# A change to a kernel

A Trainium2 kernel in raw Bass. Each change is traced through the code before it is run; then its result is given, and at the end why.

## The inputs

From the reference program:

~~~python
kernel_name = 'mk_adaln_attn_ffn_d1_seqx_r4_aaa5e3'
~~~

The reference program's inputs, by name, type and shape:

~~~text
x: float32 [64, 64, 256]
cond_64: float32 [64, 64]
fside_16xSxS_0: float32 [16, 64, 64]
mask_BxS_bk0: bool [64, 64]
L0_cond_wt: float32 [8, 256]
L0_cond_wg: float32 [8, 64]
L0_cond_w_gate: float32 [8, 256, 128]
L0_cond_w_up: float32 [8, 256, 128]
L0_cond_w_down: float32 [8, 128, 256]
L0_cond_sw_gate: float32 [256, 256]
L0_cond_sw_up: float32 [256, 256]
L0_cond_sw_down: float32 [256, 256]
L0_attn_Wq: float32 [256, 256]
L0_attn_Wk: float32 [256, 256]
L0_attn_Wv: float32 [256, 256]
L0_attn_Wo: float32 [256, 256]
L0_attn_rel_emb: float32 [32, 16]
L0_cond2_g_in: float32 [256]
L0_cond2_null_attn_bias: float32 [16]
L0_cond2_Wq: float32 [256, 1024]
L0_cond2_Wkv: float32 [256, 128]
L0_cond2_Wo: float32 [1024, 256]
L0_cond2_g_out: float32 [256]
L0_ffn_router_w: float32 [64, 256]
L0_ffn_correction_bias: float32 [64]
L0_ffn_up_w: float32 [64, 256, 128]
L0_ffn_down_w: float32 [64, 128, 256]
L0_ffn_shared_up_w: float32 [256, 512]
L0_ffn_shared_down_w: float32 [512, 256]
~~~

## The kernel

This version passes the check below. Parts that the changes do not touch are left out, as marked.

~~~python
import math
from collections import namedtuple
from contextlib import ExitStack
import numpy as np
import concourse.bass as bass
from concourse import mybir
F32 = mybir.dt.float32
F32R = mybir.dt.float32r
U8 = mybir.dt.uint8
ALU = mybir.AluOpType
ACT = mybir.ActivationFunctionType
AX = mybir.AxisListType
P = 128
SEQS, S, D = 64, 64, 256
T = SEQS * S
NT = T // P
BT = 512
NB = T // BT
TPB = BT // P
SPB = BT // S
C = D // P
# ... lines 22 to 27 left out
H2, DH2 = 16, 64
J2 = H2 // 2
KN = S + 1
# ... lines 31 to 65 left out
    def done(self, ins):
        self.k += 1
        ins.then_inc(self.sem, 1)
        self.eng.wait_ge(self.sem, self.base + self.k)
    def close(self):
        assert self.k == self.per, (self.k, self.per)
def wait(eng, sem, value):
    if not (isinstance(value, int) and value <= 0):
        eng.wait_ge(sem, value)
# ... lines 75 to 83 left out
def build(nc, x, xT, condT, cond, bias2, mask, w1gate, w1up, w1down, wtT, wgT,
# ... lines 85 to 87 left out
    with ctx:
# ... lines 89 to 97 left out
        ps = ctx.enter_context(nc.psum_tensor("ps", [P, 8, 512], F32))
# ... lines 99 to 102 left out
        ident = sb("ident", [P, P])
# ... lines 104 to 106 left out
        wq, wk, wv, wo = (wide[:, A1_FREE + i * C * D:A1_FREE + (i + 1) * C * D].rearrange("p (c n) -> p c n", c=C)
# ... lines 108 to 122 left out
        def make_identity(pool, seen, done):
            pool.memset(ident[:], 0.0).then_inc(seen, 1)
            pool.wait_ge(seen, 1)
            pool.affine_select(out=ident[:], in_=ident[:], compare_op=ALU.not_equal, fill=1.0, base=0,
# ... lines 127 to 141 left out
        def router1():
            ph = ExitStack()
            with ph:
# ... lines 145 to 162 left out
                def _(sp):
# ... lines 164 to 172 left out
                    for dst, src in ((wq, wqT), (wk, wkT), (wv, wvT), (wo, woT)):
                        sp.dma_start(dst, src.rearrange("(c p) n -> p c n", p=P)).then_inc(a1_in, 16)
                    sp.wait_ge(rel_sb, len(runs))
                    sp.dma_start(rel_rows.rearrange("q h r -> h q r"),
                                 reld.unsqueeze(1).to_broadcast([H1, S, REL])).then_inc(rel_out, 16)
# ... lines 178 to 194 left out
                def _(pe):
# ... lines 196 to 198 left out
                    def body(b):
# ... lines 200 to 202 left out
                        pe.matmul(ps[:, 0, :], wg[:],
                                  cT[:, bass.ds(b * SPB, SPB)].unsqueeze(2).to_broadcast([P, SPB, S]),
# ... lines 205 to 207 left out
                        for t in range(TPB):
                            last = pe.transpose(ps[:, 1, t * P:(t + 1) * P], lT[:, t * P:(t + 1) * P], ident[:])
# ... lines 210 to 212 left out
                def _(act):
                    def body(b):
# ... lines 215 to 217 left out
                        act.copy(xh[:, :, bass.ds(b * BT, BT)], feat[:, :, bass.ds(b * BT, BT)]).then_inc(xh_ready, 1)
                    turns(act, NB, body)
                    act.wait_ge(w_in[0], 48)
                    act.copy(wh[:, 0, :], wf[:, 0, :]).then_inc(wh_ready, 1)
# ... lines 222 to 224 left out
                def _(dve):
                    dve.wait_ge(rel_in, 16)
                    for lo, hi, bucket in runs:
                        dve.tensor_copy(reld[:, lo:hi], rel[:, bucket:bucket + 1].to_broadcast([H1, hi - lo])
# ... lines 229 to 240 left out
                    dve.tensor_tensor(s1[:], s1[:], stat[:].unsqueeze(2).to_broadcast([P, NT, E1]),
# ... lines 242 to 245 left out
                    st.done(dve.tensor_tensor(s1[:], s1[:], stat[:].unsqueeze(2).to_broadcast([P, NT, E1]), ALU.mult))
# ... lines 247 to 258 left out
                    dve.tensor_tensor(comb1[:, :, 0:E1], s1[:], stat[:].unsqueeze(2).to_broadcast([P, NT, E1]),
                                      ALU.mult)
                    dve.memset(comb1[:, :, E1:N1], 1.0)
        def experts():
# ... lines 263 to 265 left out
            with ph:
# ... lines 267 to 288 left out
                def _(sp):
                    def body(i):
# ... lines 291 to 293 left out
                        for g in range(NBLK // 8 // (TURNS - 1)):
                            sp.dma_start(slots8[bass.ds(i * (NBLK // 8 // (TURNS - 1)) + g, 1)]
                                         .rearrange("o p b d -> p (o b) d"),
                                         pad_row.unsqueeze(1).to_broadcast([P, 8, ROW])).then_inc(padded, 16)
# ... lines 298 to 336 left out
                def _(act):
                    def weights(pair, w):
                        act.wait_ge(w_in[w], (pair + 1) * 48)
                        wait(act, y_ps, (pair * 2 + w - 1) * NB)
                        act.copy(wh[:, w, :], wf[:, w, :]).then_inc(wh_ready, 1)
                    def body(turn, final):
                        for n in range(PER):
# ... lines 344 to 349 left out
                            act.copy(hh[:, n % 2, :], h[:, n % 2, :]).then_inc(hh_ready, 1)
# ... lines 351 to 399 left out
        def attention1(ph, flat, later):
# ... lines 401 to 404 left out
            PAIRS, RG = H1 // 2, 4
# ... lines 406 to 419 left out
            pT = flat[:, 4096:6144].rearrange("p (w j q) -> p w j q", w=2, j=PAIRS)
# ... lines 421 to 423 left out
            oT = part(2 * C * P).rearrange("p (w c q) -> p w c q", w=2, c=C)
            bst = sb("bst", [P, 6])
# ... lines 426 to 430 left out
            pT_ps, pT_sb, o_ps, oT_sb, yo_ps, added, stats, tile_done = (
                sem(n) for n in ("pT_ps", "pT_sb", "o_ps", "oT_sb", "yo_ps", "added", "stats", "tile_done"))
# ... lines 433 to 454 left out
            def gpsimd_program(pool):
# ... lines 456 to 469 left out
                def keys_apart(b, c):
# ... lines 471 to 473 left out
                    pool.tensor_tensor(kpd[:, b % 2, c], kk.unsqueeze(2).to_broadcast([P, SPB, 2, S]),
                                       own2[:].unsqueeze(1).unsqueeze(3).to_broadcast([P, SPB, 2, S]),
                                       ALU.mult).then_inc(kpd_ready, 1)
                def shift(n):
                    q = sc[:, n % TPB]
                    pool.wait_ge(s_max, n + 1)
                    pool.tensor_tensor(q, q, mx[:, n % TPB].unsqueeze(2).to_broadcast([P, H1, S]),
                                       ALU.subtract).then_inc(s_sh, 1)
                def normalize(n):
                    q = sc[:, n % TPB]
                    pool.wait_ge(r_ready, n + 1)
                    pool.tensor_tensor(q, q, rs[:, n % TPB].unsqueeze(2).to_broadcast([P, H1, S]),
# ... lines 486 to 501 left out
            def tensor_program(pe):
                def item(k):
# ... lines 504 to 507 left out
                    elif i < 2:
                        for t in range(TPB):
                            last = pe.transpose(ps[:, 1, t * P:(t + 1) * P],
                                                acc[:, b * TPB + t, i * P:(i + 1) * P], ident[:])
# ... lines 512 to 538 left out
                def transpose_p(n):
                    pe.wait_ge(p_ready, n + 1)
                    wait(pe, pT_sb, n)
                    for j in range(PAIRS):
                        last = pe.transpose(ps[:, 6 + j // 4, (j % 4) * P:(j % 4 + 1) * P],
                                            sc[:, n % TPB, 2 * j:2 * j + 2, :].rearrange("p h k -> p (h k)"),
                                            ident[:])
                    last.then_inc(pT_ps, 1)
                def outputs(n):
                    b, t = n // TPB, n % TPB
                    pe.wait_ge(pT_sb, n + 1)
# ... lines 550 to 552 left out
                    for c in range(C):
                        for s in range(2):
                            for jj in range(4):
                                j = 4 * c + jj
                                last = pe.matmul(ps[32 * jj:32 * (jj + 1), 0, c * P + s * S:c * P + (s + 1) * S],
                                                 vbd[:, b % 2, t, j, s].rearrange("p h d -> p (h d)"),
                                                 pT[:, n % 2, j, s * S:(s + 1) * S], start=True, stop=True)
                    last.then_inc(o_ps, 1)
                def project(n):
                    pe.wait_ge(oT_sb, n + 1)
                    for c in range(C):
                        last = pe.matmul(ps[:, 0, D:2 * D], oT[:, n % 2, c, :], wo[:, c, :],
# ... lines 565 to 593 left out
            def scalar_program(act):
                def item(k):
# ... lines 596 to 604 left out
                    if i == 0:
                        act.copy(hT[:, 0, :], ps[:, 1, :]).then_inc(item_out, 1)
                    elif i < 4:
                        wait(act, kpd_ready, (b - 1) * C + i - 1)
                        act.copy(kT[:, i - 2, :], ps[:, 1, :]).then_inc(item_out, 1)
# ... lines 610 to 613 left out
                    else:
# ... lines 615 to 617 left out
                        for dst, src in value_parts(b, 0):
                            last = act.copy(dst, src)
# ... lines 620 to 623 left out
                def transposed_p(n):
                    act.wait_ge(pT_ps, n + 1)
                    wait(act, o_ps, n - 1)
                    act.copy(pT[:, n % 2].rearrange("p j q -> p (j q)"), ps[:, 6:8, :].rearrange("p a b -> p (a b)")
                             ).then_inc(pT_sb, 1)
                def output(n):
                    act.wait_ge(o_ps, n + 1)
                    wait(act, yo_ps, n - 1)
                    act.copy(oT[:, n % 2].rearrange("p c q -> p (c q)"), ps[:, 0, 0:C * P]).then_inc(oT_sb, 1)
# ... lines 633 to 651 left out
            def vector_program(dve):
# ... lines 653 to 684 left out
                def projected(n):
# ... lines 686 to 691 left out
                    dve.bn_stats(bst[:], acc[:, n, :]).then_inc(stats, 1)
                    dve.wait_ge(stats, n + 1)
                    dve.bn_aggr(mv1[:, n, :], bst[:]).then_inc(tile_done, 1)
# ... lines 695 to 724 left out
        def attention2(ph, flat):
# ... lines 726 to 734 left out
            wq = piece(C * H2 * DH2).rearrange("p (c n) -> p c n", c=C)
            wkv = sb("wkv", [P, C, 2 * DH2])
            wkk = sb("wkk", [P, C, 2, DH2])
            wo = piece(J2 * D).rearrange("p (j n) -> p j n", j=J2)
            gin = sb("gin", [P, C])
            bias = piece(2 * J2 * KN).rearrange("p (h j k) -> p h j k", h=2, j=J2)
            mask8 = sb("mask8", [P, NT, S], U8)
            madd = piece(NT * KN).rearrange("p (t k) -> p t k", t=NT)
            bm = piece(4 * J2 * KN).rearrange("p (w h j k) -> p w h j k", w=2, h=2, j=J2)
            xb = piece(TPB * D).rearrange("p (t d) -> p t d", t=TPB)
            xT_ = piece(C * BT).rearrange("p (c t) -> p c t", c=C)
            q = piece(J2 * BT).rearrange("p (j t) -> p j t", j=J2)
            k = piece(SPB * KN).rearrange("p (s k) -> p s k", s=SPB)
            v = sb("v", [P, SPB, DH2])
# ... lines 749 to 762 left out
            sc = over([2, 2, 4, KN], False)
            mx = sb("mx", [P, 2, 8])
            rs = sb("rs", [P, 2, 8])
            pT = flat[:, 4096:5120].rearrange("p (a j q) -> p a j q", a=2, j=4)
            pn = flat[:, 5120:6144].rearrange("p (a j h k) -> p a j h k", a=2, j=4, h=2)
            vnull, vminus = sb("vnull", [P, 1]), sb("vminus", [1, DH2])
            oT = over([J2, P])
            bst = sb("bst", [P, 6])
# ... lines 771 to 774 left out
            causal, madd_ready, kk_ready, null_ready, vnull_in = (
                sem(n) for n in ("causal", "madd_ready", "kk_ready", "null_ready", "vnull_in"))
# ... lines 777 to 780 left out
            pT_ps, pT_sb, o_ps, oT_sb, yo_ps, tile_done, dve_step = (
                sem(n) for n in ("pT_ps", "pT_sb", "o_ps", "oT_sb", "yo_ps", "tile_done", "dve_step"))
# ... lines 783 to 785 left out
            before = sb("before", [P, P])
            ones = sb("ones", [P, P])
# ... lines 788 to 832 left out
            att = part(TPB * D).rearrange("p (t d) -> p t d", t=TPB)
# ... lines 834 to 837 left out
            stage = part(TPB * K2 * ROW).rearrange("p (t k r) -> p t k r", t=TPB, k=K2)
            route_in, made, init, eps_added, rooted, zc_ready, z_ready = (
                sem(n) for n in ("route_in", "made", "init", "eps_added", "rooted", "zc_ready", "z_ready"))
            score_ready, sel_ready, rank_read = sem("score_ready"), sem("sel_ready"), sem("rank_read")
            relu_ready, h_ready, sy_done, z_staged, w_staged, tables, tables_out, route_step = (
                sem(n) for n in ("relu_ready", "h_ready", "sy_done", "z_staged", "w_staged",
                                 "tables", "tables_out", "route_step"))
            sent = [sem(f"sent{t}") for t in range(TPB)]
            FILLS = 5
            HB = 2 * TPB
            M = NB * HB
            END = M + 19
            def pieces(b, i):
                r, nxt = b - 1, b + 1
                return (
                    (("Q", b, 1, 2), ("KV", b, 1)),
                    (("Q", b, 1, 3), ("X", nxt, 0), ("D", b - 2, 0)),
                    (("Q", nxt, 0, 0),),
                    (("Z", r, 0), ("Z", r, 1), ("Q", nxt, 0, 1), ("D", b - 2, 1)),
                    (("L", r), ("U", r, 0)),
                    (("U", r, 1), ("Q", nxt, 0, 2), ("Q", nxt, 0, 3), ("KV", nxt, 0)),
                    (("U", r, 2), ("X", nxt, 1), ("U", r, 3)),
                    (("R", r), ("Q", nxt, 1, 0), ("Q", nxt, 1, 1)))[i]
            def present(piece):
                return (1 if piece[0] in ("Q", "KV", "X") else 0) <= piece[1] < NB
            place = {}
            for m in range(END):
                for piece in pieces(m // HB, m % HB):
                    if present(piece):
                        place[piece] = len(place) % 2, len(place) // 2 + 1
            def routed(m):
                return [(r, m - HB * (r + 1)) for r in (m // HB - 1, m // HB - 2, m // HB - 3) if 0 <= r < NB]
            def load(sp):
                sp.dma_start(gin[:], g_in).then_inc(small_in, 16)
                sp.dma_start(wkv[:], wkv2.rearrange("(c p) n -> p c n", p=P)).then_inc(wkv_in, 16)
                for h in range(2):
                    sp.dma_start(bias[0:S, h, :, 0:S],
# ... lines 875 to 881 stand in the diff
                    sp.dma_start(k[h * DH2:(h + 1) * DH2, :, S:KN],
                                 cond[0, :].rearrange("(d o) -> d o", o=1).unsqueeze(1)
                                 .to_broadcast([DH2, SPB, 1])).then_inc(null_ready, 16)
                for h in range(2):
                    sp.dma_start(vnull[h * DH2:(h + 1) * DH2], cond[1, :].rearrange("(d o) -> d o", o=1)
                                 ).then_inc(vnull_in, 16)
                sp.dma_start(vminus[:], cond[1:2, :]).then_inc(vnull_in, 16)
                sp.dma_start(wq, wq2.rearrange("(c p) n -> p c n", p=P)).then_inc(w_in, 16)
                sp.dma_start(wo, wo2.rearrange("(j p) n -> p j n", p=P)).then_inc(wo_in, 16)
                sp.dma_start(goutb[:], g_row.to_broadcast([P, D])).then_inc(route_in, 16)
                sp.dma_start(cb[:], cbias.rearrange("(o e) -> o e", o=1).to_broadcast([P, E2])).then_inc(route_in, 16)
                sp.dma_start(rw[:], rwT.rearrange("(c p) e -> p c e", p=P)).then_inc(route_in, 16)
                for s in range(2):
                    sp.dma_start(mask8[s * S:(s + 1) * S],
                                 mask.rearrange("(t s) k -> s t k", s=2)[s:s + 1]
                                 .to_broadcast([S, NT, S])).then_inc(mask_in, 16)
            def sync_program(sp):
                sp.dma_start(w_su, up2s).then_inc(route_in, 16)
                sp.dma_start(w_sd, down2s).then_inc(route_in, 16)
                sp.wait_ge(tile_done, NT)
                sp.dma_start(w_up, up2).then_inc(w_res, 16)
                sp.wait_ge(z_staged, NT)
                sp.wait_ge(w_staged, NT)
                for bank in range(2):
                    sp.wait_ge(freed[bank], max(count for at_, count in place.values() if at_ == bank))
                sp.dma_start(w_dn[:, 0:EARLY], down2[:, 0:EARLY]).then_inc(wd_in, 16)
                sp.wait_ge(tables, 1)
                sp.dma_start(block_expert.rearrange("(c p) -> p c", p=P).unsqueeze(2), be_i[:].unsqueeze(2)
                             ).then_inc(tables_out, 16)
                sp.wait_ge(tables_out, 16)
            def pool_constants(pool):
                pool.memset(before[:], 1.0).then_inc(made, 1)
                pool.wait_ge(made, 1)
                pool.affine_select(out=before[:], in_=before[:], compare_op=ALU.is_gt, fill=0.0, base=0,
                                   pattern=[[1, P]], channel_multiplier=-1).then_inc(made, 1)
                pool.memset(ones[:], 1.0).then_inc(made, 1)
                pool.iota(ids_i[:], pattern=[[-P * K2, NT], [-1, K2]], base=T * K2, channel_multiplier=-K2
                          ).then_inc(made, 1)
                pool.iota(blk_i[:], pattern=[[P, 3]], base=0, channel_multiplier=1).then_inc(made, 1)
            def causal_bias(pool):
                pool.wait_ge(bias_in, 32)
                for h in range(2):
                    pool.affine_select(out=bias[0:S, h, :, 0:S], in_=bias[0:S, h, :, 0:S], compare_op=ALU.is_ge,
                                       fill=MASKED, base=0, pattern=[[0, J2], [-1, S]], channel_multiplier=1
                                       ).then_inc(causal, 1)
            def gpsimd_program(pool):
                pool.wait_ge(causal, 3)
                pool.wait_ge(bias2_in, 64)
                pool.wait_ge(madd_ready, 1)
                def bias_mask(n):
                    wait(pool, s_add, 2 * (n - 1))
                    pool.tensor_tensor(bm[:, n % 2].rearrange("p h j k -> p (h j) k"),
                                       bias.rearrange("p h j k -> p (h j) k"),
                                       madd[:, n:n + 1, :].to_broadcast([P, H2, KN]),
                                       ALU.add).then_inc(bm_ready, 1)
                def normalize(m):
                    pool.wait_ge(r_ready, m + 1)
                    wait(pool, pT_ps, m - 1)
                    pool.tensor_tensor(pn[:, m % 2].rearrange("p j h k -> p h j k"), sc[:, m % 2, :, :, 0:S],
                                       rs[:, m % 2].rearrange("p (h j) -> p h j", h=2).unsqueeze(3).to_broadcast([P, 2, 4, S]),
# ... lines 942 to 946 left out
                        pool.wait_ge(z_staged, r * TPB + t + 1)
                    for k_ in range(K2 // 2 * (i % 2), K2 // 2 * (i % 2 + 1)):
                        pool.indirect_dma_start(
                            out=x_slots, out_offset=bass.IndirectOffsetOnAxis(ap=sidx[:, t, k_:k_ + 1], axis=0),
                            in_=stage[:, t, k_, :], in_offset=None).then_inc(sent[t], 16)
                bias_mask(0)
                normalize(0)
                bias_mask(1)
                for m in range(END):
                    if m + 1 < M:
                        normalize(m + 1)
                    if m % 2 == 1 and (m + 3) // 2 < NT:
                        bias_mask((m + 3) // 2)
                    for r, age in routed(m):
                        if 11 <= age < 11 + HB:
                            send(r, age - 11)
                for t in range(TPB):
                    pool.wait_ge(sent[t], NB * 16 * K2)
            def tensor_program(pe):
                def ready(*names):
                    for bank in range(2):
                        counts = [place[name][1] for name in names if name in place and place[name][0] == bank]
                        if counts:
                            pe.wait_ge(freed[bank], max(counts))
                def opened(name):
                    bank, count = place[name]
                    wait(pe, freed[bank], count - 1)
                    return ps[:, 4 + bank, :], filled[bank]
                def scores(m):
                    b, i, t, g = m // HB, m % HB, m // 2 % TPB, m % 2
                    if i % 4 == 0:
                        u = i // 4
                        ready(*[("Q", b, u, jj) for jj in range(4)], ("KV", b, u))
                    wait(pe, s_add, m)
                    for jj in range(4):
                        j = 4 * g + jj
# ... lines 983 to 989 stand in the diff
                def transpose_p(m):
                    pe.wait_ge(p_ready, m + 1)
                    wait(pe, pT_sb, m - 1)
                    for jj in range(4):
                        last = pe.transpose(ps[:, 6 + m % 2, jj * P:(jj + 1) * P], pn[:, m % 2, jj].rearrange("p h k -> p (h k)"), ident[:])
                    last.then_inc(pT_ps, 1)
                def outputs(m):
                    t = m // 2 % TPB
                    pe.wait_ge(pT_sb, m + 1)
                    wait(pe, oT_sb, m)
# ... lines 1000 to 1008 stand in the diff
                    pe.wait_ge(oT_sb, 2 * n + 2)
                    wait(pe, tile_done, n)
                    for j in range(J2):
                        last = pe.matmul(ps[:, 1, 0:D], oT[:, j, :], wo[:, j, :],
                                         start=(j == 0), stop=(j == J2 - 1))
                    last.then_inc(yo_ps, 1)
                def features(b, u):
                    if not present(("X", b, u)):
                        return
                    bank, done = opened(("X", b, u))
                    pe.wait_ge(xb_half, 2 * (b - 1) + u + 1)
                    for c in range(C):
                        for a in range(2):
                            last = pe.transpose(bank[:, (2 * c + a) * P:(2 * c + a + 1) * P],
                                                xb[:, 2 * u + a, c * P:(c + 1) * P], ident[:])
                    last.then_inc(done, 1)
                def keys_values(b, u):
                    if not present(("KV", b, u)):
                        return
                    bank, done = opened(("KV", b, u))
                    ready(("X", b, u))
                    cols = slice(u * 2 * P, (u + 1) * 2 * P)
# ... lines 1031 to 1043 stand in the diff
                        return
                    bank, done = opened(("Q", b, u, jj))
                    ready(("X", b, u))
                    for a in range(2):
                        for c in range(C):
                            last = pe.matmul(bank[:, a * 2 * P:(a + 1) * 2 * P],
                                             wq[:, c, (2 * jj + a) * P:(2 * jj + a + 1) * P],
                                             xT_[:, c, u * 2 * P:(u + 1) * 2 * P], start=(c == 0), stop=(c == C - 1))
                    last.then_inc(done, 1)
                def z_features(r, c):
                    if not present(("Z", r, c)):
                        return
                    bank, done = opened(("Z", r, c))
                    pe.wait_ge(z_ready, r + 1)
                    for t in range(TPB):
                        last = pe.transpose(bank[:, t * P:(t + 1) * P], z[:, r % 2, t, c * P:(c + 1) * P], ident[:])
                    last.then_inc(done, 1)
                def logits(r):
                    if not present(("L", r)):
                        return
                    bank, done = opened(("L", r))
                    ready(("Z", r, 0), ("Z", r, 1))
                    for t in range(TPB):
                        for c in range(C):
                            last = pe.matmul(bank[:, t * E2:(t + 1) * E2], zT[:, c, t * P:(t + 1) * P], rw[:, c, :],
                                             start=(c == 0), stop=(c == C - 1))
                    last.then_inc(done, 1)
                def shared_up(r, i):
                    if not present(("U", r, i)):
                        return
                    bank, done = opened(("U", r, i))
                    for c in range(C):
                        last = pe.matmul(bank, w_su[:, i, c, :], zT[:, c, :], start=(c == 0), stop=(c == C - 1))
                    last.then_inc(done, 1)
                def ranks(r):
                    if not present(("R", r)):
                        return
# ... lines 1081 to 1084 left out
                    for t in range(TPB):
                        last = pe.matmul(bank[:, (t + 1) * E2:(TPB + 1) * E2], ones[:],
                                         sel[:, t:t + 1, :].to_broadcast([P, TPB - t, E2]),
# ... lines 1088 to 1104 left out
                for m in range(END):
# ... lines 1106 to 1109 left out
                        outputs(m - 1)
                    if m + 2 < M:
                        scores(m + 2)
                    if m == HB:
                        pe.wait_ge(route_in, FILLS * 16)
                    if i == 0:
                        queries(b, 1, 2)
                        keys_values(b, 1)
                    elif i == 1:
                        queries(b, 1, 3)
                        features(b + 1, 0)
                        shared_down(b - 2, 0)
                    elif i == 2:
                        queries(b + 1, 0, 0)
                    elif i == 3:
                        z_features(b - 1, 0)
                        z_features(b - 1, 1)
                        queries(b + 1, 0, 1)
                        shared_down(b - 2, 1)
                    elif i == 4:
                        logits(b - 1)
                        shared_up(b - 1, 0)
                    elif i == 5:
                        shared_up(b - 1, 1)
                        queries(b + 1, 0, 2)
                        queries(b + 1, 0, 3)
                        keys_values(b + 1, 0)
                    elif i == 6:
                        shared_up(b - 1, 2)
                        features(b + 1, 1)
                        shared_up(b - 1, 3)
                    else:
                        ranks(b - 1)
                        queries(b + 1, 1, 0)
                        queries(b + 1, 1, 1)
                    if i % 2 == 0 and 0 < m <= M:
# ... lines 1146 to 1153 stand in the diff
                last.then_inc(kk_ready, 1)
                act.wait_ge(vnull_in, 48)
                act.activation(vminus[:], vminus[:], ACT.Copy, scale=-1.0).then_inc(kk_ready, 1)
                act.wait_ge(small_in, 16)
            def scalar_program(act):
                def source(name):
                    bank, count = place[name]
                    act.wait_ge(filled[bank], count)
                    return ps[:, 4 + bank, :], freed[bank]
                def exponential(m):
                    act.wait_ge(s_sh, m + 1)
                    act.activation(sc[:, m % 2], sc[:, m % 2], ACT.Exp).then_inc(e_ready, 1)
                def transposed(m):
                    act.wait_ge(pT_ps, m + 1)
                    wait(act, o_ps, m - 1)
                    act.copy(pT[:, m % 2].rearrange("p j q -> p (j q)"), ps[:, 6 + m % 2, :]).then_inc(pT_sb, 1)
                def output(m):
# ... lines 1171 to 1177 stand in the diff
                        return
                    act.wait_ge(dev_known, 1 if b < 5 else 2)
                    if ("X", b - 1, u) in place:
                        bank, count = place["X", b - 1, u]
                        act.wait_ge(filled[bank], count)
                    for a in range(2):
                        n = b * TPB + 2 * u + a
                        act.activation(xb[:, 2 * u + a, :], acc[:, n, :], ACT.Identity, bias=negm[:, n:n + 1]
                                       ).then_inc(centred, 1)
                    act.wait_ge(centred, 4 * (b - 1) + 2 * u + 2)
                    for a in range(2):
                        n = b * TPB + 2 * u + a
                        last = act.activation(xb[:, 2 * u + a, :], xb[:, 2 * u + a, :], ACT.Copy, scale=rstd[:, n:n + 1])
                    last.then_inc(xb_half, 1)
                def features(b, u):
                    if not present(("X", b, u)):
                        return
                    src, done = source(("X", b, u))
                    for c in range(C):
                        last = act.activation(xT_[:, c, u * 2 * P:(u + 1) * 2 * P], src[:, c * 2 * P:(c + 1) * 2 * P],
                                              ACT.Copy, scale=gin[:, c:c + 1])
                    last.then_inc(done, 1)
                def keys_values(b, u):
                    if not present(("KV", b, u)):
                        return
                    src, done = source(("KV", b, u))
                    act.copy(k[:, 4 * u:4 * u + 4, 0:S], src[:, 0:2 * P].rearrange("p (s k) -> p s k", s=4))
                    for s in range(2):
                        for h in range(2):
                            last = act.copy(
                                v[h * S:(h + 1) * S, 4 * u:4 * u + 4, :].rearrange("p (t s) d -> p t s d", s=2)[:, :, s, :],
                                src[s * S:(s + 1) * S, 2 * P:2 * P + 2 * DH2].rearrange("p (t d) -> p t d", t=2))
                    last.then_inc(done, 1)
                def queries(b, u, jj):
                    if not present(("Q", b, u, jj)):
                        return
                    src, done = source(("Q", b, u, jj))
                    act.activation(q[:, 2 * jj:2 * jj + 2, u * 2 * P:(u + 1) * 2 * P],
                                   src.rearrange("p (j t) -> p j t", j=2), ACT.Copy, scale=DH2 ** -0.5).then_inc(done, 1)
# ... lines 1217 to 1227 left out
                def z_features_0(r):
                    src, done = source(("Z", r, 0))
                    act.copy(zT[:, 0, :], src).then_inc(done, 1)
# ... lines 1231 to 1240 left out
                def stage_z(r, t):
                    wait(act, sent[t], r * 16 * K2)
                    act.copy(stage[:, t, :, 0:D], z[:, r % 2, t, :].unsqueeze(1).to_broadcast([P, K2, D])
# ... lines 1244 to 1291 left out
                    elif i == 7:
                        queries(b + 1, 1, 0)
                        queries(b + 1, 1, 1)
            def dve_constants(dve):
                dve.wait_ge(made, 5)
                for zero in (free, used, be):
                    dve.memset(zero[:], 0.0)
                dve.memset(nxt[:], 1.0)
                dve.memset(ones64[:], 1.0)
                dve.tensor_copy(blk[:], blk_i[:])
                dve.tensor_copy(ids[:], ids_i[:]).then_inc(init, 1)
                dve.wait_ge(init, 1)
            def mask_terms(dve):
                dve.wait_ge(mask_in, 32)
                dve.memset(madd[:, :, S:KN], 0.0)
                dve.tensor_scalar(madd[:, :, 0:S], mask8[:], 1.0, -MASKED, ALU.subtract, ALU.mult
                                  ).then_inc(madd_ready, 1)
            def normalized(dve, b):
                for t in range(TPB):
                    n = b * TPB + t
                    last = dve.tensor_scalar(xb[:, t, :], acc[:, bass.ds(n, 1), :].rearrange("p o d -> p (o d)"),
                                             mv1[:, bass.ds(n, 1), 0], rstd[:, bass.ds(n, 1)],
                                             ALU.subtract, ALU.mult)
                last.then_inc(xb_ready, 1)
            ITEMS = 4 + J2
            def on_act(i):
                return i in (0, 2) or i >= 4 and i % 2 == 0
            def item_pe(pe, i, out):
                if i < C:
                    pe.wait_ge(xb_ready, 1)
                    for t in range(TPB):
                        last = pe.transpose(out[:, t * P:(t + 1) * P], xb[:, t, i * P:(i + 1) * P], ident[:])
                elif i == 2:
                    pe.wait_ge(kk_ready, 2)
                    pe.wait_ge(made, 3)
                    pe.wait_ge(null_ready, 32)
                    for c in range(C):
# ... lines 1329 to 1340 stand in the diff
                        last = pe.matmul(out, wq[:, c, (i - 4) * P:(i - 3) * P], xT_[:, c, :],
                                         start=(c == 0), stop=(c == C - 1))
                return last
            def item_act(act, i, src):
                if i == 0:
                    return act.activation(xT_[:, 0, :], src, ACT.Copy, scale=gin[:, 0:1])
                if i == 2:
                    return act.copy(k[:, :, 0:S], src.rearrange("p (s k) -> p s k", s=SPB))
                return act.activation(q[:, i - 4, :], src, ACT.Copy, scale=DH2 ** -0.5)
            def item_dve(dve, i, src):
                if i == 1:
                    return dve.tensor_scalar(xT_[:, 1, :], src, gin[:, 1:2], None, ALU.mult)
                if i == 3:
                    for s in range(2):
                        for h in range(2):
                            last = dve.tensor_copy(
                                v[h * S:(h + 1) * S].rearrange("p (t s) d -> p t s d", s=2)[:, :, s, :],
                                src[s * S:(s + 1) * S, 0:TPB * DH2].rearrange("p (t d) -> p t d", t=TPB))
                    return last
                return dve.tensor_scalar(q[:, i - 4, :], src, DH2 ** -0.5, None, ALU.mult)
            def vector_program(dve):
                def shift(m, st):
                    dve.wait_ge(s_ps, m + 1)
                    dve.wait_ge(bm_ready, m // 2 + 1)
                    wait(dve, p_ready, m - 1)
                    dve.tensor_tensor(sc[:, m % 2], ps[:, 2:4, :].rearrange(
                        "p h (j k) -> p h j k", j=4)[:, :, :, 0:KN], bm[:, m // 2 % 2, :, 4 * (m % 2):4 * (m % 2) + 4, :],
                        ALU.add).then_inc(s_add, 1)
                    dve.wait_ge(s_add, m + 1)
                    s_ = sc[:, m % 2].rearrange("p h j k -> p (h j) k")
                    st.done(dve.tensor_reduce(mx[:, m % 2], s_, AX.X, ALU.max))
                    dve.tensor_tensor(s_, s_, mx[:, m % 2].unsqueeze(2).to_broadcast([P, 8, KN]), ALU.subtract
                                      ).then_inc(s_sh, 1)
                def row_sums(m, st):
                    dve.wait_ge(e_ready, m + 1)
                    st.done(dve.tensor_reduce(rs[:, m % 2], sc[:, m % 2].rearrange("p h j k -> p (h j) k"), AX.X, ALU.add))
                    dve.reciprocal(rs[:, m % 2], rs[:, m % 2]).then_inc(r_ready, 1)
                def projected(n, st):
                    r, t = n // TPB, n % TPB
                    dve.wait_ge(yo_ps, n + 1)
                    if t == 0:
                        wait(dve, zc_ready, r)
                    dve.tensor_copy(att[:, t, :], ps[:, 1, 0:D])
                    st.done(dve.bn_stats(bst[:], ps[:, 1, 0:D]))
                    dve.bn_aggr(mvb[:, t, :], bst[:]).then_inc(tile_done, 1)
                    dve.wait_ge(tile_done, n + 1)
                    if t + 1 == TPB:
                        wait(dve, z_ready, r)
                        dve.tensor_scalar(sd[:], mvb[:, :, 1], EPS, None, ALU.add).then_inc(eps_added, 1)
                def center_z(r, st):
                    dve.wait_ge(rooted, r + 1)
                    st.done(dve.reciprocal(sd[:], sd[:]))
                    wait(dve, z_staged, (r - 1) * TPB)
                    for t in range(TPB):
                        last = dve.scalar_tensor_tensor(z[:, r % 2, t, :], att[:, t, :], mvb[:, t, 0:1], goutb[:],
                                                        ALU.subtract, ALU.mult)
                    last.then_inc(zc_ready, 1)
                def z_features_1(r):
                    bank, count = place["Z", r, 1]
                    dve.wait_ge(filled[bank], count)
                    dve.tensor_copy(zT[:, 1, :], ps[:, 4 + bank, :]).then_inc(freed[bank], 1)
                def scores_of(r, st):
                    bank, count = place["L", r]
                    dve.wait_ge(freed[bank], count)
                    st.done(dve.tensor_scalar(score[:, r % 2], score[:, r % 2], 1.0, None, ALU.add))
                    st.done(dve.reciprocal(score[:, r % 2], score[:, r % 2]))
                    st.done(dve.tensor_tensor(sfc[:], score[:, r % 2], cb[:].unsqueeze(1).to_broadcast([P, TPB, E2]), ALU.add))
                    grp = sfc[:].rearrange("p t (g e) -> p (t g) e", g=GROUPS)
                    dve.tensor_tensor(hi[:], grp[:, :, 0:4], grp[:, :, 4:8], ALU.max)
                    st.done(dve.tensor_tensor(lo[:], grp[:, :, 0:4], grp[:, :, 4:8], ALU.min))
                    def merge(h_, l_, h_out, l_out, tmp, n):
                        dve.tensor_tensor(h_out, h_[:, :, 0:n], h_[:, :, n:2 * n], ALU.max)
                        dve.tensor_tensor(tmp, h_[:, :, 0:n], h_[:, :, n:2 * n], ALU.min)
                        st.done(dve.tensor_tensor(l_out, l_[:, :, 0:n], l_[:, :, n:2 * n], ALU.max))
                        st.done(dve.tensor_tensor(l_out, l_out, tmp, ALU.max))
                    merge(hi[:], lo[:], hi2[:], lo2[:], t2[:], 2)
                    merge(hi2[:], lo2[:], hi[:, :, 0:1], lo[:, :, 0:1], t2[:, :, 0:1], 1)
                    st.done(dve.tensor_tensor(gs[:].rearrange("p t (g o) -> p (t g) o", o=1), hi[:, :, 0:1],
                                              lo[:, :, 0:1], ALU.add))
                def choose(r, st):
                    grp = sfc[:].rearrange("p t (g e) -> p (t g) e", g=GROUPS)
                    for t in range(TPB):
                        last = dve.max(top8[:, t, :], gs[:, t, :])
# ... lines 1424 to 1429 left out
                    st.done(dve.tensor_tensor(grp, grp, gl[:].rearrange("p t g -> p (t g)").unsqueeze(2)
                                              .to_broadcast([P, GR, 8]), ALU.mult))
# ... lines 1432 to 1439 left out
                def weigh(r, st):
# ... lines 1441 to 1445 left out
                    st.done(dve.tensor_tensor(score[:, r % 2], score[:, r % 2], stat[:].unsqueeze(2).to_broadcast([P, TPB, E2]),
# ... lines 1447 to 1458 left out
                def slots_of_blocks(r, st):
                    rank, tot = ranked[:, 0:TPB, :], ranked[:, TPB, :]
                    def over(ap, shape):
                        return ap.unsqueeze(1).to_broadcast(shape)
# ... lines 1463 to 1471 left out
                def slots_of_rows(r, st):
                    rank, tot = ranked[:, 0:TPB, :], ranked[:, TPB, :]
                    def over(ap, shape):
                        return ap.unsqueeze(1).to_broadcast(shape)
# ... lines 1476 to 1479 left out
                    dve.tensor_tensor(le[:], over(end[:], [P, 3, E2]), blk[:].unsqueeze(2).to_broadcast([P, 3, E2]),
                                      ALU.is_le)
                    st.done(dve.tensor_tensor(fresh[:], blk[:], used[:].to_broadcast([P, 3]), ALU.is_ge))
# ... lines 1483 to 1485 left out
                    st.done(dve.tensor_tensor(fresh[:], blk[:], end[:, E2 - 1:E2].to_broadcast([P, 3]), ALU.is_lt))
# ... lines 1487 to 1558 left out
        def attentions():
            ph = ExitStack()
            with ph:
                flat = ph.enter_context(nc.sbuf_tensor("flat", [P, 8192], F32))
# ... lines 1563 to 1585 left out
        def slot_experts():
            ph = ExitStack()
            with ph:
# ... lines 1589 to 1666 left out
                def _(pe):
                    pe.wait_ge(be_in, 16)
                    regs = [pe.alloc_register(name=f"expert{i}") for i in range(GB)]
                    def turn(n, w, q, live, u):
                        if live(0):
# ... lines 1672 to 1674 left out
                            for b in range(GB):
                                for c in range(C):
                                    last = pe.transpose(ps[:, b // 2, (b % 2 * C + c) * P:(b % 2 * C + c + 1) * P],
                                                        xs[:, w % XR, b, c * P:(c + 1) * P], ident[:])
# ... lines 1679 to 1706 left out
                def _(act):
# ... lines 1708 to 1710 left out
                    def turn(n, w, q, live, u):
                        if live(0):
# ... lines 1713 to 1715 left out
                            for b in range(GB):
                                last = act.copy(up[:, w % 2, b], w_up[:, bass.ds(e[b], 1)].rearrange("p o c m -> p (o c) m"))
                            last.then_inc(up_ready, 1)
                            act.wait_ge(t_ps, n + 1)
                            act.copy(xsT[:, w % 2, 0:2].rearrange("p b c m -> p (b c m)"), ps[:, 0, :]).then_inc(t_act, 1)
# ... lines 1721 to 1872 left out
~~~

## The check

Each version is built for the chip and then run in the instruction-level simulator with its race detector on. The run must end, and the outputs must be finite and agree with the reference within bounds. A version can fail by a data race, a semaphore race, a deadlock, NaN or inf, wrong values, a read of memory that it has not written, or a refusal by the build. The simulator fills memory that was never written with NaN and refuses most reads of bytes that still belong to an earlier tile. The race detector takes semaphore waits and drains, with what follows from them, as order. Queue order serves between TensorE's matmuls and transposes, except in the row-tile case below; on another engine it does not order a compute instruction's write after an earlier compute instruction's read, whatever the distance. It also counts as data races, when nothing orders them, two engines on one PSUM bank and 32-partition quadrant, reads included; two matmuls from different row tiles of one tiling mode into one bank and quadrant; and two Pool instructions in which different Q7 cores both read or both write the same 16 partitions, the cores being counted from each operand's start partition. A wait on an engine's compute instruction covers its earlier compute instructions. Most reads of SBUF or PSUM bytes last written under another tensor's name are refused, padding included.

## Change 1, to the kernel above

~~~diff
--- before.py
+++ after.py
@@ -875,7 +875,7 @@
                                  bias2.rearrange("(j h) q k -> h q j k", h=2)[h]).then_inc(bias_in, 16)
                 for s in range(2):
                     for h in range(2):
-                        sp.dma_start(bias[s * S:(s + 1) * S, h, :, S:KN],
+                        sp.dma_start(bias[s * S:(s + 1) * S, h ^ s, :, S:KN],
                                      nbias.rearrange("(j h) -> h j", h=2)[h:h + 1].unsqueeze(2)
                                      .to_broadcast([S, J2, 1])).then_inc(bias2_in, 16)
                 for h in range(2):
@@ -983,7 +983,7 @@
                         for s in range(2):
                             for h in range(2):
                                 last = pe.matmul(
-                                    ps[s * S:(s + 1) * S, 2 + h, jj * P:jj * P + KN],
+                                    ps[s * S:(s + 1) * S, 2 + (h ^ s), jj * P:jj * P + KN],
                                     q[h * DH2:(h + 1) * DH2, j, t * P + s * S:t * P + (s + 1) * S],
                                     k[h * DH2:(h + 1) * DH2, 2 * t + s, :], start=True, stop=True)
                     last.then_inc(s_ps, 1)
@@ -1000,9 +1000,9 @@
                     for s in range(2):
                         for h in range(2):
                             last = pe.matmul(
-                                ps[h * DH2:(h + 1) * DH2, 0, :].rearrange(
-                                    "p (j s q) -> p j s q", j=4, s=2)[:, :, s, :],
-                                v[h * S:(h + 1) * S, 2 * t + s, :], pT[h * S:(h + 1) * S, m % 2, :, s * S:(s + 1) * S],
+                                ps[h * DH2:(h + 1) * DH2, s, D:2 * D].rearrange("p (j q) -> p j q", j=4),
+                                v[(h ^ s) * S:((h ^ s) + 1) * S, 2 * t + s, :],
+                                pT[(h ^ s) * S:((h ^ s) + 1) * S, m % 2, :, s * S:(s + 1) * S],
                                 start=True, stop=True)
                     last.then_inc(o_ps, 1)
                 def project(n):
@@ -1031,13 +1031,13 @@
                     for c in range(C):
                         pe.matmul(bank[:, 0:2 * P], wkk[:, c].rearrange("p a d -> p (a d)"), xT_[:, c, cols],
                                   start=(c == 0), stop=(c == C - 1))
+                    pe.matmul(bank[:, 2 * P:2 * P + 2 * DH2], ones[0:1, :],
+                              vminus[:].unsqueeze(1).to_broadcast([1, 2, DH2]), start=True, stop=False)
                     for a in range(2):
                         for c in range(C):
-                            pe.matmul(bank[:, 2 * P + a * DH2:2 * P + (a + 1) * DH2],
-                                      xT_[:, c, (2 * u + a) * P:(2 * u + a + 1) * P],
-                                      wkv[:, c, DH2:2 * DH2], start=(c == 0), stop=False)
-                        last = pe.matmul(bank[:, 2 * P + a * DH2:2 * P + (a + 1) * DH2], ones[0:1, :], vminus[:],
-                                         start=False, stop=True)
+                            last = pe.matmul(bank[:, 2 * P + a * DH2:2 * P + (a + 1) * DH2],
+                                             xT_[:, c, (2 * u + a) * P:(2 * u + a + 1) * P],
+                                             wkv[:, c, DH2:2 * DH2], start=False, stop=(a == 1 and c == C - 1))
                     last.then_inc(done, 1)
                 def queries(b, u, jj):
                     if not present(("Q", b, u, jj)):
@@ -1146,8 +1146,9 @@
                         project(m // 2 - 1)
             def act_constants(act):
                 act.wait_ge(causal, 2)
-                act.copy(bias[S:P, :, :, 0:S].rearrange("p h j k -> p (h j) k"),
-                         bias[0:S, :, :, 0:S].rearrange("p h j k -> p (h j) k")).then_inc(causal, 1)
+                for h in range(2):
+                    last = act.copy(bias[S:P, 1 - h, :, 0:S], bias[0:S, h, :, 0:S])
+                last.then_inc(causal, 1)
                 act.wait_ge(wkv_in, 16)
                 for h in range(2):
                     last = act.copy(wkk[:, :, h, :], wkv[:, :, 0:DH2])
@@ -1171,7 +1172,8 @@
                     g = m % 2
                     act.wait_ge(o_ps, m + 1)
                     wait(act, yo_ps, m // 2)
-                    act.activation(oT[:, 4 * g:4 * g + 4, :].rearrange("p j q -> p (j q)"), ps[:, 0, :], ACT.Identity,
+                    act.activation(oT[:, 4 * g:4 * g + 4, :].rearrange("p j (s q) -> p s j q", s=2),
+                                   ps[:, 0:2, D:2 * D].rearrange("p s (j q) -> p s j q", j=4), ACT.Identity,
                                    bias=vnull[:, 0:1]).then_inc(oT_sb, 1)
                 def normalized(b, u):
                     if not 1 <= b < NB:
@@ -1329,12 +1331,12 @@
                         last = pe.matmul(out, wkk[:, c].rearrange("p a d -> p (a d)"), xT_[:, c, :],
                                          start=(c == 0), stop=(c == C - 1))
                 elif i == 3:
+                    pe.matmul(out[:, 0:TPB * DH2], ones[0:1, :], vminus[:].unsqueeze(1).to_broadcast([1, TPB, DH2]),
+                              start=True, stop=False)
                     for t in range(TPB):
                         for c in range(C):
-                            pe.matmul(out[:, t * DH2:(t + 1) * DH2], xT_[:, c, t * P:(t + 1) * P],
-                                      wkv[:, c, DH2:2 * DH2], start=(c == 0), stop=False)
-                        last = pe.matmul(out[:, t * DH2:(t + 1) * DH2], ones[0:1, :], vminus[:],
-                                         start=False, stop=True)
+                            last = pe.matmul(out[:, t * DH2:(t + 1) * DH2], xT_[:, c, t * P:(t + 1) * P],
+                                             wkv[:, c, DH2:2 * DH2], start=False, stop=(t == TPB - 1 and c == C - 1))
                 else:
                     pe.wait_ge(w_in, 16)
                     for c in range(C):
~~~

### Trace

1. Hunks in order.
- a. Null-column DMA: destination `bias[s*S:(s+1)*S, h ^ s, :, S:KN]`; `bias2_in` unchanged.
- b. `scores`: output bank `2 + (h ^ s)`.
- c. `outputs`: output moves from bank 0 to bank `s`, columns `D:2*D`; `v` and `pT` read at partitions `(h ^ s) * S`.
- d. `keys_values` on PE: one `vminus` seed matmul with `start=True`, the rest `start=False`.
- e. `act_constants`: the bias copy becomes two copies with `h` swapped; `causal`.
- f. ACT `output`: reads `ps[:, 0:2, D:2*D]`, banks 0 and 1, into `oT`.
- g. `item_pe` `i == 3`: the same seed-first form.

2. Layout (a, b, e). For partitions 64..127 (s=1), slot `h'` of bank 2+h' holds head parity 1-h'. The copy writes `bias[S:P, 1 - h]` from `bias[0:S, h]`, which matches. The null column goes to slot `h ^ s` from `nbias` row `h`, which matches too. The four DMAs still add 64, the value in `pool.wait_ge(bias2_in, 64)`. `causal` reaches 2 from the two selects and 3 from `last.then_inc(causal, 1)`; a wait on the last copy covers the first. The two copies read partitions 0..63 and write disjoint slots of 64..127.

3. Values in c and f. `pn` is laid out `j h k`, so after `transpose_p` the partitions of `pT` are (slot, key) and the columns are (s, query). Head `h` of sequence `s` sits in slot `h ^ s`, so `pT[(h ^ s) * S:...]` at columns `s * S` is the right block. `v` holds the same values in both halves: the copy loop writes `v[h * S:(h + 1) * S]` from one `src` for both `h`. Output is 64 partitions by 4×64 = 256 columns, `D:2*D` = 256..511 of bank `s`. ACT reads `p s j q` on both sides with shape [128, 2, 4, 64], and `oT[:, j]` again has columns (s, q). The arithmetic is preserved.

4. Row tiles in b. Does any bank and quadrant get two row tiles? The row tile is `h`. Bank 2: (s0, h0) into partitions 0..63, (s1, h1) into 64..127. Bank 3: (s0, h1) into 0..63, (s1, h0) into 64..127. Each quadrant sees a single row tile over all `jj` and all `m`.

5. Row tiles in c. Bank 0 (s=0): partitions 0..63 from rows 0..63, partitions 64..127 from rows 64..127. Bank 1 (s=1): partitions 0..63 from rows 64..127, partitions 64..127 from rows 0..63. One row tile per bank and quadrant again. `project` writes bank 1 with 128 rows and 128 columns, another tiling mode, and queue order serves between those TensorE instructions.

6. Accumulation in d. The K group writes columns 0..255 and ends before the seed. The seed's `start=True` clears the bank's bits on all four quadrants (M = 128), keeps the K data, writes -vnull to columns 256..383 and sets their bits. The Trainium skill, PSUM — Partial Sum Buffer, states that a matmul without the first flag adds where the bit is set, so the four following matmuls add onto the seed. In g the seed covers columns 0..255 = 4×64 and the eight matmuls add the same way. The moving operand steps 0 in a free dim on one partition, with dim 0 of count 1; it names no other partition. `vminus` is covered by `pe.wait_ge(kk_ready, 2)` and `ones` by `pe.wait_ge(made, 3)` at item 2, ahead of item 3.

7. Written bits shared in bank 1. `project(n)` accumulates j = 0..7 in columns 0..255 in one unbroken run of matmuls. `outputs` uses `start=True, stop=True` and cannot fall inside that run, since matmuls execute in program order. Clearing bits later leaves the projected data readable.

8. New sharing of bank 1. Before the change, in the `attention2` loop over m, only PE `project` wrote it and DVE `projected` read it: `dve.tensor_copy(att[:, t, :], ps[:, 1, 0:D])` and `bn_stats(bst[:], ps[:, 1, 0:D])`, all 128 partitions. These were ordered by `dve.wait_ge(yo_ps, n + 1)` and `wait(pe, tile_done, n)`. Now PE `outputs(m)` writes bank 1 and ACT `output(m)` reads it, on all quadrants. The same page of the Trainium skill states that two engines on one bank and quadrant collide even at different addresses, reads included. Does any wait keep these apart from DVE?

9. PE order in the loop. Iteration m issues `outputs(m - 1)`, `scores(m + 2)`, the pieces, and last `project(m // 2 - 1)`. Its condition line reads `if i % 2 == 0 and 0 < m <= M`. So m=2 issues `outputs(1)` and then `project(0)`; m=3 issues `outputs(2)`; m=4 issues `outputs(3)` and then `project(1)`. Lines 1106 to 1109, ahead of `outputs`, are left out.

10. First trip. After `project(0)` raises `yo_ps` to 1, DVE `projected(0)` reads bank 1. PE `outputs(2)` waits on `pT_sb >= 3` and `oT_sb >= 2`.
- `oT_sb >= 2` was already met by `project(0)`, whose wait is `2 * n + 2` = 2.
- `pT_sb >= 3` comes from ACT `transposed(2)`, which waits on `pT_ps >= 3` and `o_ps >= 1`. Behind `pT_ps` stand `p_ready >= 3` and `r_ready >= 3`, that is DVE `row_sums(2)`.
- The DVE program order is left out. The chain would need `projected(0)` issued before `row_sums(2)`. `transposed(2)` must precede `outputs(2)` at m=3, and `scores(2)` is issued near m=0, well before `project(0)` at the end of m=2.
- Neither printed wait names `tile_done`. The only PE wait on it is in `project(1)`, issued after `outputs(2)` and `outputs(3)`.
On the printed lines, PE's write to bank 1 columns 256..511 is unordered against DVE's read of columns 0..255.

11. ACT against DVE. `output(2)` waits `o_ps >= 3` and `yo_ps >= 1`. The second is the very event that releases `projected(0)`. It does not wait for `tile_done`, so ACT's read of bank 1 and DVE's read of bank 1 share all quadrants with no order between them.

12. ACT against PE. `output(2)` (g=0) raises `oT_sb` to 3 before `outputs(3)`, and `project(1)` waits for 4, covering `output(3)`. `output(2)` follows `project(0)` through `yo_ps >= 1`. This pair is closed by those waits.

13. Middle and last trips. For n=15, `project(15)` comes at m=32, `outputs(32)` at m=33 waits `pT_sb >= 33` and `oT_sb >= 32`, and `tile_done >= 16` is awaited on PE only in `project(16)` at m=34: the same gap. With M = 64, the last `project(31)` at m=64 has no `outputs` after it, so the gap recurs for n = 0..30.

14. Deadlock and counts. No increment or wait value changed; `last` in d and g still names the final matmul. No new buffer is allocated.

15. Weighing. Layout, accumulation and operands hold, so wrong values are not expected from the arithmetic. The fault is bank 1, now used by `outputs` and ACT `output` while DVE `projected` reads it, with `tile_done` awaited on PE only by the next `project`. It is first met at tile 0, between `outputs(2)` and `projected(0)`. The forecast is a PSUM bank conflict reported as a data race.

Verdict before the run: it fails with a data race (chance of passing: 10 in 100).

### Result

The version failed with a data race.

~~~text
PsumBankConflict: PSUM bank conflict (core 0): DVE READ(ps) and the earlier PE WRITE(ps) both use PSUM bank 1, partitions 0-31, and nothing orders them: the earlier instruction is PE instruction #3670 and engine DVE is only synchronized with PE instructions through #3663.
Prior Instruction I-6246 :  PE Matmult out=[dt.float32@ps_set+768:[[4096, 64], [1, 256]]] in=[dt.float32@flat_set+528448:[[8192, 64], [128, 4], [1, 64]], dt.float32@a2_v_set+32960:[[512, 64], [1, 64]]] start_tensor_calc=True stop_tensor_calc=True tile_size=(64, 64) tile_position=(64, 0) 
Current Instruction I-11577 : DVE TensorCopy wait:S[a2_yo_ps]>=1 out=[dt.float32@wide_set+4096:[[16384, 128], [1, 256]]] in=[dt.float32@ps_set+512:[[4096, 128], [1, 256]]] 
~~~

## Trying a fix

Steps 8 to 11 found this fault. The DVE TensorCopy waiting on `a2_yo_ps` >= 1 is `projected(0)`. PE #3670, writing `ps_set+768` (bank 1, column 256) with v block 3 and `pT` slot 0, is `outputs(2)`. DVE is ordered only through #3663, the end of `project(0)`.

~~~diff
--- before.py
+++ after.py
@@ -998,4 +998,5 @@
                     pe.wait_ge(pT_sb, m + 1)
                     wait(pe, oT_sb, m)
+                    wait(pe, tile_done, m // 2)
                     for s in range(2):
                         for h in range(2):
~~~

`outputs(m)` follows `project(m // 2 - 1)`, so waiting for `m // 2` tiles puts PE after DVE's bank reads; `o_ps` passes that order to ACT `output(m)`. The risk is a cycle if DVE or ACT needs later PE work before `projected`. At tile 0, DVE was ordered only through #3663, so no wait before it depended on `outputs(2)`. Later tiles likely keep that order, though their routing is partly left out. Chance of passing: 85 in 100.

The patched version passed the check.

The run confirms that `wait(pe, tile_done, m // 2)` closes the conflict without a deadlock on any tile, which the forecast held only likely because it rested on left-out lines; the patched version was not run on a chip. It cures the fault and gives up the overlap of `outputs(m)`, and of the PE work behind it, with `projected(m // 2 - 1)`. The older `wait(pe, tile_done, n)` in `project` is now redundant, as is the new wait at odd m.

## Why change 1 failed

The Trainium skill, PSUM — Partial Sum Buffer, gives the rule, and the message agrees: two engines on one bank and quadrant collide even at disjoint columns. In the original kernel no printed `attention2` line but `project` named bank 1 as its output (the bank behind `out` in `item_pe` is left out), and `wait(pe, tile_done, n)` protected the read.

By the same page a chip is harmed when the accesses overlap: a collision error and mostly wrong reads (not run).

The trace in hindsight. Steps 8 and 10 decided it, and they hold.

Steps 9 and 10 rested on left-out lines (the head of the PE loop, the DVE program order). The result settles that no chain through `row_sums(2)` orders this pair. The order of item 2 before item 3 in step 6 was also unprinted; the patched version keeps the seed-first matmuls and passes.

Step 11's second pair, ACT `output(2)` against `projected(0)`, is not in the message. The patched version orders it too, since `output(2)` waits for `o_ps`, which `outputs(2)` now raises only after `tile_done` has reached 1.

To carry over. When a matmul output moves into spare columns of a PSUM bank already in use, list every engine that touches that bank and quadrant and find the waits, direct or through other engines, that order each pair of accesses by two engines. Disjoint columns give no protection, and a release semaphore such as `tile_done` guards only the instruction that waits on it and what is ordered after that instruction, on its own engine or through later waits on others.
